# A change to a kernel

A Trainium2 kernel in raw Bass. Each change is traced through the code before it is run; then its result is given, and at the end why.

## The kernel

This version passes the check below. Parts that the changes do not touch are left out, as marked.

~~~python
from contextlib import ExitStack
import concourse.bass as bass
from concourse import mybir
F32 = mybir.dt.float32
BF16 = mybir.dt.bfloat16
F16 = mybir.dt.float16
U32 = mybir.dt.uint32
ALU = mybir.AluOpType
ACT = mybir.ActivationFunctionType
AX = mybir.AxisListType
P = 128
EPS = 1e-5
FIRST = 16
LAM_MAX = 0.9995
class Signal:
    def __init__(self, sem, per_batch, first=0):
        self.sem = sem
        self.per_batch = per_batch
        self.first = first
    def at(self, batch, n):
        return batch * self.per_batch + (n + self.first)
class BankUses:
    def __init__(self, uses, filled, read):
        self.uses = uses
        self.place = {u[0]: i for i, u in enumerate(uses)}
        assert len(self.place) == len(uses)
        self.filled = Signal(filled, len(uses))
        self.read = {r: Signal(s, sum(u[2] == r for u in uses), first=FIRST) for r, s in read.items()}
    def bank(self, name):
        return self.uses[self.place[name]][1]
    def wait_filled(self, eng, b, name):
        eng.wait_ge(self.filled.sem, self.filled.at(b, self.place[name] + 1))
    def wait_bank_free(self, eng, b, name):
        i = self.place[name]
        before = [u[0] for u in self.uses[:i] if u[1] == self.uses[i][1]]
        if before:
            self.wait_read(eng, b, before[-1])
    def wait_read(self, eng, b, name):
        i = self.place[name]
# ... lines 40 to 42 left out
    def wait_read_before(self, eng, b, name):
        i = self.place[name]
# ... lines 45 to 47 left out
        eng.wait_ge(self.read[reader].sem, self.read[reader].at(b, n))
    def wait_last_read(self, eng, b, bank):
        self.wait_read_before(eng, b, [u[0] for u in self.uses if u[1] == bank][-1])
    def wait_all_read(self, eng, b):
# ... lines 52 to 59 stand in the diff
        self.ssm_in, self.ssm_rates, self.ssm_parts = ssm_in, ssm_rates, ssm_parts
        self.ssm_step, self.ssm_gate, self.ssm_out = ssm_step, ssm_gate, ssm_out
        self.tile, self.mixture_out = tile, mixture_out
def mlp_tiles(experts, rows, shared):
# ... lines 64 to 74 left out
def build(nc, t, out):
    B, T, D = t["x"].shape
    TT = T // P
    HW = 512
    NH = T // HW
    TH = HW // P
    E = t["Wg0"].shape[1]
    HEADS = 16
    EF = D // HEADS
    DH = t["cs1"].shape[1]
    NS = t["A"].shape[1]
    BC = 3 * 2 * NS
    R0 = t["W2_0"].shape[1]
    R1 = t["W2_1"].shape[1]
    SH = t["W1_1"].shape[1] // R1 - E
    TILES = {"B": mlp_tiles(E, R0, 0), "D": mlp_tiles(E, R1, SH)}
    NT = {s: len(TILES[s]) for s in "BD"}
    VK = NH * EF
# ... lines 93 to 99 stand in the diff
            return ctx.enter_context(nc.sbuf_tensor(name, shape, dt))
        def sem(name):
            return ctx.enter_context(nc.semaphore(name))
        def signal(name, per_batch):
            return Signal(sem(name), per_batch)
        banks = [ctx.enter_context(nc.psum_tensor(f"bank{i}", [P, HW], F32)) for i in range(8)]
        Wk, Wq = sb("Wk", [P, D]), sb("Wq", [P, D])
        Wo = sb("Wo", [P, EF, D])
        cs1 = sb("cs1_w", [P, DH])
        cs2 = sb("cs2_w", [DH, P])
        Win, Wz, Wdt, Wout = (sb(n, [P, D]) for n in ("Win_w", "Wz_w", "Wdt_w", "Wout_w"))
        Wbc = sb("Wbc_w", [P, BC])
        SPLIT = {n: t[n].shape[1] for n in ("Wv", "W1_0", "W3_0", "W1_1", "W3_1")}
        Whi = {n: sb(f"{n}_hi", [P, m], F16) for n, m in SPLIT.items()}
        Wlo = {n: sb(f"{n}_lo", [P, m], F16) for n, m in SPLIT.items()}
        W1 = {"B": "W1_0", "D": "W1_1"}
        W3 = {"B": "W3_0", "D": "W3_1"}
        W2 = {s: sb(f"W2_{s}w", [P, NT[s], D]) for s in "BD"}
        Wgate = {"B": sb("Wg_0w", [P, E]), "D": sb("Wg_1w", [P, E])}
        gate_bias = sb("gate_bias", [P, E])
        cols = sb("cols", [P, 10])
        COL = {n: i for i, n in enumerate(("decay", "cs_b2", "cs_b1", "b_in", "bg", "bout", "convb", "bdt", "bbc"))}
# ... lines 122 to 130 stand in the diff
        ident16 = sb("ident16", [P, P], BF16)
        sel_bc = sb("sel_bc", [BC, 2 * NS, P], BF16)
        sel_gate = sb("sel_gate", [3 * E, E, P], BF16)
        expert_no = sb("expert_no", [P, TT, E])
        expert_i = sb("expert_i", [P, TT * E], U32)
        neg_half = sb("neg_half", [P, TT])
        eps_t = sb("eps_t", [P, TT])
# ... lines 138 to 144 stand in the diff
                ("out", "C", B - 1): x1, ("in", "D", B - 1): x1, ("norm", "D", B - 1): x0}
        stats_b = sb("stats_b", [P, TT, 6])
        mv_b, ve_b, rstd_b = sb("mv_b", [P, TT, 2]), sb("ve_b", [P, TT]), sb("rstd_b", [P, TT])
        upad = sb("upad", [P, T + 2])
        xs = sb("xs", [P, T])
        dt = sb("dt", [P, T])
        w = sb("w", [P, T])
        z = sb("z", [P, T])
        y = sb("y", [P, T])
        arena = sb("arena", [P, 10 * T])
        dA = arena[:, 0:4 * T].rearrange("p (r n) -> p r n", n=T)
        dBx = arena[:, 4 * T:6 * T].rearrange("p (r n) -> p r n", n=T)
        hst = arena[:, 6 * T:8 * T].rearrange("p (r n) -> p r n", n=T)
# ... lines 158 to 164 stand in the diff
        sp_abs, sp_log = prod[:, 0, :], prod[:, 1, :]
        bc_f, bc_r = arena[0:BC, 4 * T:5 * T], arena[0:BC, 5 * T:6 * T]
        hid, lam_th, lam, kT, qT = xs[0:DH, :], dt, w, z, y
        kv = arena[:, 4 * T:5 * T].rearrange("p (r n) -> p r n", n=HW)
        xA = arena[:, 5 * T:6 * T].bitcast(F16)
        qs = arena[:, 8 * T:10 * T].rearrange("p (r n) -> p r n", n=HW)
        S = arena[:, 0:EF * HW].rearrange("p (r n) -> p r n", n=HW)
        x_parts = {s: sb(f"x_parts{s}", [P, 2 * T], F16) for s in "BD"}
        x_parts["A"] = xA
        def parts_of(s, b):
            buf = x_parts[{("B", 0): "D", ("D", B - 1): "B"}.get((s, b), s) if isinstance(b, int) else s]
            return buf[:, 0:T], buf[:, T:2 * T]
# ... lines 177 to 180 left out
        XN = {"A": upad[:, 1:T + 1].rearrange("p (j d) -> p j d", d=D), "B": x0,
              "C": xs[:].rearrange("p (j d) -> p j d", d=D), "D": x4}
        def stream(role, s, b):
            usual = {"in": XIN, "out": XOUT, "norm": XN}[role][s]
# ... lines 185 to 199 stand in the diff
        g_idx = sb("g_idx", [P, TT, 8], U32)
        g_idf = sb("g_idf", [P, TT, 2])
        g_mx, g_sum, g_rs, g_den, g_rd = (sb(f"g_{n}", [P, TT]) for n in ("mx", "sum", "rs", "den", "rd"))
        g_parts = sb("g_parts", [P, TT, 3, E], BF16)
        gT = {s: sb(f"gT{s}", [3 * E, T], BF16) for s in "BD"}
        norm_uses = [("lnT0", 5, "act"), ("lnT1", 6, "act")]
        usesA = list(norm_uses)
# ... lines 207 to 215 left out
        usesC = list(norm_uses)
# ... lines 217 to 219 left out
        for s in range(NS + 2):
            for kind, n in (("B", s), ("C", s - 2)):
                if 0 <= n < NS:
# ... lines 223 to 227 left out
        def gate_first(s, k):
            if not 0 <= k < NH * NT[s]:
                return None
            h, i = divmod(k, NT[s])
# ... lines 232 to 234 left out
            return h * E + e
# ... lines 236 to 248 left out
        U = {}
        for s, uses in (("A", usesA), ("B", mixture_uses("B")), ("C", usesC), ("D", mixture_uses("D")),
                        ("PB", usesP), ("PD", usesP)):
            U[s] = BankUses(uses, sem(f"{s}_bank_filled"),
# ... lines 253 to 264 stand in the diff
        veps = {s: signal(f"{s}_var_eps_done", 1) for s in "ABCD"}
        rstd = {s: signal(f"{s}_rstd_done", 1) for s in "ABCD"}
        xn = {s: signal(f"{s}_normalised", TT) for s in "ABCD"}
        xT = {s: signal(f"{s}_norm_f32_moved", NH) for s in "ABD"}
# ... lines 269 to 277 left out
        c_dA, c_scan = signal("C_dA", NS), signal("C_scan", NS)
        c_sum, c_yz = signal("C_sum", NS - 1), signal("C_y_gated", 1)
        GATE_STEPS = {"B": 18, "D": 15}
        g_step = {s: signal(f"{s}_gate_steps", GATE_STEPS[s]) for s in "BD"}
        g_exp, g_done = ({s: signal(f"{s}_gate_{n}", 1) for s in "BD"} for n in ("exp", "parts"))
# ... lines 283 to 285 left out
        def wait_silu_slot(eng, s, b, k, done):
            if k >= RS[s]:
                U[s].wait_read(eng, b, f"b{k - RS[s]}")
                return
            o = OTHER[s]
            last = [j for j in range(NH * NT[o] - RS[o], NH * NT[o]) if j % RS[o] == k % RS[s]]
# ... lines 292 to 297 left out
        def wait_weights(eng, s):
            eng.wait_ge(s_w[s], 16 * N_W[s])
        def half(ap, h):
            return ap[:, h * HW:(h + 1) * HW]
# ... lines 302 to 316 left out
                e.tile(s, b, k, done)
            for h in range(NH):
                e.mixture_out(s, b, h, done)
        def norm_now(e, s, b):
# ... lines 321 to 331 stand in the diff
            n = NH * NT[s]
            first, last = A_FIRST, n - A_TAIL
            units = steady((first, last, VK + LAG), n)
            for k in range(n):
                mixture_step(e, s, b, k, done, before)
                if k == 0:
                    e.norm_transposed("A", a, done)
                if k == 1:
                    e.attention_start(a)
                for u in units.get(k, ()):
                    e.attention_step(a, u, done)
                if ahead and k == DOWN_LAG + NH:
                    e.stats(*ahead)
                if ahead and k == DOWN_LAG + NH + 2:
                    e.norm(*ahead)
                if k == last:
                    for h in range(NH):
                        e.attention_end(a, h)
                if k == last + 1:
                    e.stats(*prep)
                if k == last + 3:
                    e.norm(*prep)
                if k == last + 4:
                    e.norm_transposed(*prep, done)
# ... lines 356 to 358 left out
        def ssm_beside(e, c, s, b, done, prep, before, ahead):
            n = NH * NT[s]
            first, last = C_FIRST, n - C_TAIL[s]
            units = steady((first, last, 3 * (NS + 2)), n)
            for k in range(n):
                mixture_step(e, s, b, k, done, before)
                if k == 0:
                    e.norm_transposed("C", c, done)
                if k == 1:
                    e.ssm_in(c)
                if k == first - 4:
                    e.ssm_rates(c)
# ... lines 371 to 378 left out
                if k == last + 3:
                    e.stats(*prep)
                if k == last + 5:
                    e.norm(*prep)
                if k == last + 6:
                    e.norm_transposed(*prep, done)
                if k == last + 7:
                    e.logits(*prep)
                if ahead and k == last - 4:
                    e.stats(*ahead)
                if ahead and k == last - 2:
                    e.norm(*ahead)
            e.gates(*prep)
        def prepare(e, s, b, done):
            norm_now(e, s, b)
            e.norm_transposed(s, b, done)
            e.logits(s, b)
            e.gates(s, b)
        def counts(**n):
# ... lines 398 to 408 stand in the diff
                ssm_beside(e, i, "B", i + 1, counts(A=i + 2, B=i + 1, C=i, D=i, PB=i + 2, PD=i), ("D", i),
                           ("D", i - 1), ("A", i + 2))
                attention_beside(e, i + 2, "D", i, counts(A=i + 2, B=i + 2, C=i + 1, D=i, PB=i + 2, PD=i + 1),
                                 ("B", i + 2), ("B", i + 1), ("C", i + 1))
# ... lines 413 to 415 left out
            norm_now(e, "C", i + 1)
# ... lines 417 to 421 left out
        def nothing(*_):
# ... lines 423 to 425 left out
        def _(sp):
            xv = t["x"].rearrange("b (j p) d -> b p j d", p=P)
            ov = out.rearrange("b (j p) d -> b p j d", p=P)
            def load_x(b):
# ... lines 430 to 442 stand in the diff
            for j in range(per):
                rows = min(P, R0 - j * P)
                sp.dma_start(w2v[0:rows, :, j, :],
                             t["W2_0"][:, j * P:j * P + rows, :].rearrange("e r d -> r e d")).then_inc(s_w["B"], 16)
            for dst, n in ((Win, "Win"), (Wz, "Wz"), (Wdt, "Wdt"), (Wout, "Wout"), (Wbc, "Wbc"), (convw, "convw"), (A_sb, "A")):
                sp.dma_start(dst[:], t[n]).then_inc(s_w["C"], 16)
            for n in ("b_in", "bg", "bout", "convb", "bdt"):
                sp.dma_start(col[n], t[n]).then_inc(s_w["C"], 16)
            sp.dma_start(col["bbc"][0:BC], t["bbc"]).then_inc(s_w["C"], 16)
            sp.dma_start(Wgate["D"][:], t["Wg1"]).then_inc(s_w["D"], 16)
            sp.dma_start(gate_bias[:], t["gate_bias"]).then_inc(s_w["D"], 16)
            sp.dma_start(W2["D"][:], t["W2_1"].rearrange("e r d -> r e d")).then_inc(s_w["D"], 16)
            def next_x(b):
                sp.wait_ge(xl["B"].sem, xl["B"].at(b, 1))
                U["PB"].wait_filled(sp, b, "logits")
                load_x(b + 1)
            def store_x(b):
                U["D"].wait_read(sp, b, LAST_OUT)
                sp.dma_start(ov[b], x4[:, :, :]).then_inc(x_out.sem, 16)
            next_x(0)
            next_x(1)
            with sp.Fori(0, B - 3) as b:
                store_x(b)
                next_x(b + 2)
            for b in range(B - 3, B):
                store_x(b)
            sp.wait_ge(x_out.sem, x_out.at(B, 0))
        @block.gpsimd
# ... lines 471 to 498 stand in the diff
                pool.wait_ge(veps[s].sem, veps[s].at(b, 1))
                pool.tensor_tensor(rstd_b[:], ve_b[:], neg_half[:], ALU.pow).then_inc(rstd[s].sem, 1)
            def attention_step(b, u, done):
                k = u - 1
# ... lines 503 to 507 left out
                pool.tensor_tensor(qs[:, k % 4, :], half(qT, k // EF), S[:, k % EF, :], ALU.mult).then_inc(a_qs.sem, 1)
            def ssm_gate(b):
                add_state(b, NS - 1)
            def add_state(b, n):
# ... lines 512 to 514 left out
                pool.tensor_tensor(y[:], y[:], prod[:, n % 2, :], ALU.add).then_inc(c_sum.sem, 1)
            def ssm_step(b, u, done):
                s, part = divmod(u, 3)
                if part == 0 and 1 <= s - 3:
                    add_state(b, s - 3)
            def tile(s, b, step, done):
# ... lines 521 to 525 left out
                    return
                q = k // NT[s] * E + e
                U[s].wait_read(pool, b, f"g{q}")
                U[s].wait_read(pool, b, f"a{k}")
# ... lines 530 to 544 stand in the diff
            def filled(s, ins):
                ins.then_inc(U[s].filled.sem, 1)
            def product(bank, weight, c0, c1, s, b, h):
                hi, lo = Whi[weight][:, c0:c1], Wlo[weight][:, c0:c1]
# ... lines 549 to 552 left out
            def norm_transposed(s, b, done):
                u = NORM_U[s]
                wait_banks(pe, ("A", "C", "PB", "PD"), done_now(s, b, done))
                for h in range(NH):
                    bank = fill(u, b, f"lnT{h}")
                    for j in range(TH):
                        pe.wait_ge(xn[s].sem, xn[s].at(b, h * TH + j + 1))
                        last = pe.transpose(bank[:, j * P:(j + 1) * P], stream("norm", s, b)[:, h * TH + j, :], ident[:])
# ... lines 561 to 568 left out
            def transpose_out(s, b, h, acc):
                U[s].wait_read(pe, b, f"{acc}{h}")
                bank = fill(s, b, f"outT{h}")
                for j in range(TH):
                    last = pe.transpose(bank[:, j * P:(j + 1) * P], oT[s][:, h, j * P:(j + 1) * P], ident[:])
# ... lines 574 to 577 left out
            def value(b, k):
                f = k % EF
                filled("A", product(fill("A", b, f"v{k}"), "Wv", f * P, (f + 1) * P, "A", b, k // EF))
            def attention_start(b):
# ... lines 582 to 589 left out
                pe.wait_ge(xl["A"].sem, xl["A"].at(b, 1))
                for k in range(LAG):
                    value(b, k)
            def attention_step(b, u, done):
# ... lines 594 to 606 left out
            def attention_end(b, h):
                transpose_out("A", b, h, "o")
            def ssm_in(b):
# ... lines 610 to 613 left out
            def ssm_rates(b):
# ... lines 615 to 619 left out
            def ssm_step(b, u, done):
                s, part = divmod(u, 3)
# ... lines 622 to 658 left out
            def down_product(s, b, k, done):
# ... lines 660 to 664 left out
                if i == 0:
                    fill(s, b, f"y{h}")
                last = pe.matmul(banks[4][:], W2[s][0:rows, i, :], h_ring[0:rows, k % RH, :],
# ... lines 668 to 670 left out
            def tile(s, b, k, done):
# ... lines 672 to 682 left out
                if k < n:
                    h, i = divmod(k, NT[s])
                    _, _, rows, r0 = TILES[s][i]
                    filled(s, product(fill(s, b, f"a{k}", rows=rows), W1[s], r0, r0 + rows, s, b, h))
# ... lines 687 to 690 left out
                if 0 <= j < n:
                    h, i = divmod(j, NT[s])
                    _, _, rows, r0 = TILES[s][i]
                    filled(s, product(fill(s, b, f"b{j}", rows=rows), W3[s], r0, r0 + rows, s, b, h))
                if k >= DOWN_LAG:
                    down_product(s, b, k - DOWN_LAG, done)
            def mixture_out(s, b, h, done):
                if h == 0:
                    for u in ("A", "C", "PB", "PD"):
# ... lines 700 to 705 stand in the diff
                mixture_out=mixture_out, logits=logits, gates=nothing), pe)
        @block.scalar
# ... lines 708 to 721 stand in the diff
                return banks[U[s].bank(name)][0:rows, :]
            def norm_transposed(s, b, done):
                u = NORM_U[s]
                for h in range(NH):
# ... lines 726 to 731 left out
            def attention_start(b):
                for h in range(NH):
                    U["A"].wait_filled(act, b, f"cs{h}")
                    read("A", act.activation(half(hid, h), bank("A", f"cs{h}", DH), ACT.Tanh, bias=col["cs_b1"][0:DH]))
                for h in range(NH):
                    U["A"].wait_filled(act, b, f"k{h}")
                    read("A", act.activation(half(kT, h), bank("A", f"k{h}"), ACT.Copy, scale=down["Wv"]))
# ... lines 739 to 741 left out
                for h in range(NH):
                    U["A"].wait_filled(act, b, f"lam{h}")
                    ins = act.activation(half(lam_th, h), bank("A", f"lam{h}"), ACT.Tanh, bias=half_b2[:], scale=0.5)
                    read("A", ins)
            def attention_step(b, u, done):
# ... lines 747 to 751 left out
            def attention_end(b, h):
                if h == 0:
                    attention_step(b, VK + LAG, None)
            def ssm_in(b):
                for h in range(NH):
                    U["C"].wait_filled(act, b, f"u{h}")
                    read("C", act.activation(upad[:, 1 + h * HW:1 + (h + 1) * HW], bank("C", f"u{h}"), ACT.Identity,
# ... lines 759 to 762 left out
            def ssm_rates(b):
                act.wait_ge(c_conv.sem, c_conv.at(b, 3))
                act.activation(xs[:], conv[:], ACT.Silu).then_inc(c_xs.sem, 1)
                for h in range(NH):
                    U["C"].wait_filled(act, b, f"dt{h}")
                    act.activation(half(sp_abs, h), bank("C", f"dt{h}"), ACT.Abs, bias=col["bdt"]).then_inc(c_sp.sem, 1)
# ... lines 769 to 774 left out
                act.activation(sp_abs, sp_abs, ACT.Exp, scale=-1.0).then_inc(c_sp.sem, 1)
                act.wait_ge(c_sp.sem, c_sp.at(b, NH + 1))
                act.activation(sp_log, sp_abs, ACT.Ln, bias=1.0).then_inc(c_sp.sem, 1)
            def ssm_parts(b):
                act.wait_ge(c_r.sem, c_r.at(b, 1))
                for dst, rows, s in ((bc_parts, slice(2 * NS, 4 * NS), c_midc), (bc_mid, slice(4 * NS, 6 * NS), c_mid)):
                    act.copy(dst[rows, :], bc_r[rows, :]).then_inc(s.sem, 1)
            def decay(b, n):
                if n >= 4:
                    act.wait_ge(c_scan.sem, c_scan.at(b, n - 3))
                act.activation(dA[:, n % 4, :], dt[:], ACT.Exp, scale=A_sb[:, n:n + 1]).then_inc(c_dA.sem, 1)
            def ssm_step(b, u, done):
                s, part = divmod(u, 3)
                if u == 0:
                    act.wait_ge(c_dt.sem, c_dt.at(b, 1))
                    decay(b, 0)
                    decay(b, 1)
                elif part == 0 and s % 2 == 1 and s + 1 < NS:
                    decay(b, s + 1)
                    decay(b, s + 2)
            def ssm_out(b):
                for h in range(NH):
                    U["C"].wait_filled(act, b, f"o{h}")
                    read("C", act.activation(oT["C"][:, h, :], bank("C", f"o{h}"), ACT.Identity, bias=col["bout"]))
# ... lines 799 to 802 left out
            def gate_rows(s, b, q, done):
                if q >= RG:
                    k = max(k for k in range(NH * NT[s]) if gate_first(s, k) == q - RG + 1) - 1
# ... lines 806 to 810 left out
                read(s, act.copy(g_ring[:, q % RG, :], bank(s, f"g{q}")))
            def tile(s, b, k, done):
                if k == GATE_LAG:
                    U[s].wait_filled(act, b, "gT")
                    read(s, act.copy(gT[s][:], banks[U[s].bank("gT")].bitcast(BF16)[0:3 * E, :]))
# ... lines 816 to 818 left out
                if k < NH * NT[s]:
# ... lines 820 to 822 left out
                    read(s, act.activation(s_ring[0:rows, k % RS[s], :], bank(s, f"a{k}", rows), ACT.Silu,
                                           scale=down[W1[s]][0:rows]))
                h, i = divmod(k - DOWN_LAG, NT[s])
                if h >= 0 and i == NT[s] - 1:
# ... lines 827 to 832 stand in the diff
                mixture_out=nothing, logits=nothing, gates=gates), act)
        @block.vector
# ... lines 835 to 869 stand in the diff
                return banks[U[s].bank(name)][0:rows, :]
            BEFORE = {"B": "A", "C": "B", "D": "C"}
            def row_stats(s, b):
                x = stream("in", s, b)
# ... lines 874 to 877 left out
                for j in range(TT):
                    dve.bn_stats(stats_b[:, j, :], x[:, j, :]).then_inc(stats[s].sem, 1)
                for j in range(TT):
                    dve.wait_ge(stats[s].sem, stats[s].at(b, j + 1))
                    dve.sem_inc(s_turn_dve, 1)
                    dve.bn_aggr(mv_b[:, j, :], stats_b[:, j, :]).then_inc(mv[s].sem, 1)
            def norm(s, b):
                x = stream("in", s, b)
                if stream("norm", s, b) is x4:
                    dve.wait_ge(x_out.sem, x_out.at(b, 0))
                dve.wait_ge(mv[s].sem, mv[s].at(b, TT))
                dve.wait_ge(rstd[s].sem, rstd[s].at(b, 1))
                for j in range(TT):
                    dve.tensor_scalar(stream("norm", s, b)[:, j, :], x[:, j, :], mv_b[:, j, 0:1], rstd_b[:, j:j + 1],
                                      ALU.subtract, ALU.mult).then_inc(xn[s].sem, 1)
            def norm_transposed(s, b, done):
                if s != "C":
                    U[NORM_U[s]].wait_read(dve, b, f"lnT{NH - 1}")
                    dve.tensor_tensor(x_lo(s, b), normT(s, b), x_hi(s, b), ALU.subtract).then_inc(xl[s].sem, 1)
            def add_residual(s, b, h):
                U[s].wait_filled(dve, b, f"outT{h}")
                js = slice(h * TH, (h + 1) * TH)
                read(s, dve.tensor_tensor(stream("out", s, b)[:, js, :].rearrange("p j d -> p (j d)"),
                                          bank(s, f"outT{h}"),
                                          stream("in", s, b)[:, js, :].rearrange("p j d -> p (j d)"), ALU.add))
# ... lines 903 to 906 left out
                read("A", dve.tensor_tensor(kv[:, k % 2, :], bank("A", f"v{k}"), half(kT, k // EF), ALU.mult))
            def attention_start(b):
                for h in range(NH):
                    U["A"].wait_read(dve, b, f"lam{h}")
                    dve.tensor_scalar(half(lam, h), half(lam_th, h), lam_mul[:], lam_add[:],
                                      ALU.mult, ALU.add).then_inc(a_lin.sem, 1)
# ... lines 913 to 917 left out
            def attention_step(b, k, done):
# ... lines 919 to 927 left out
                dve.tensor_tensor_scan(S[:, f, :], half(lam, h), kv[:, k % 2, :],
                                       0.0 if h == 0 else S[:, f, HW - 1:HW], ALU.mult,
                                       ALU.add).then_inc(a_scan.sem, 1)
            def attention_end(b, h):
                add_residual("A", b, h)
            def ssm_in(b):
                U["C"].wait_read(dve, b, f"u{NH - 1}")
                dve.tensor_scalar(conv[:], upad[:, 1:T + 1], convw[:, 1:2], col["convb"], ALU.mult,
                                  ALU.add).then_inc(c_conv.sem, 1)
                for i in (0, 2):
                    dve.wait_ge(c_conv.sem, c_conv.at(b, 1 + i // 2))
                    dve.scalar_tensor_tensor(out=conv[:], in0=upad[:, i:T + i], scalar=convw[:, i:i + 1], in1=conv[:],
                                             op0=ALU.mult, op1=ALU.add).then_inc(c_conv.sem, 1)
            def ssm_rates(b):
                for h in range(NH):
                    dve.wait_ge(c_sp.sem, c_sp.at(b, h + 1))
                    read("C", dve.tensor_scalar(half(dt, h), bank("C", f"dt{h}"), col["bdt"], 0.0, ALU.add, ALU.max))
            def ssm_parts(b):
                dve.wait_ge(c_hi.sem, c_hi.at(b, 1))
                dve.tensor_tensor(bc_r, bc_f, bc_parts[:], ALU.subtract).then_inc(c_r.sem, 1)
                dve.wait_ge(c_sp.sem, c_sp.at(b, NH + 2))
                U["C"].wait_read(dve, b, f"dt{NH - 1}")
                dve.tensor_tensor(dt[:], dt[:], sp_log, ALU.add).then_inc(c_dt.sem, 1)
                dve.wait_ge(c_mid.sem, c_mid.at(b, 1))
                dve.tensor_tensor(bc_parts[4 * NS:6 * NS, :], bc_r[4 * NS:6 * NS, :], bc_mid[4 * NS:6 * NS, :],
                                  ALU.subtract).then_inc(c_lo.sem, 1)
                dve.wait_ge(c_dt.sem, c_dt.at(b, 1))
                dve.tensor_tensor(w[:], dt[:], xs[:], ALU.mult).then_inc(c_w.sem, 1)
            def ssm_step(b, u, done):
                s, part = divmod(u, 3)
# ... lines 958 to 965 left out
                        read("C", dve.tensor_tensor(half(dBx[:, s % 2, :], h), bank("C", f"B{s}_{h}"), half(w, h),
                                                    ALU.mult))
                if part == 1 and 0 <= s - 1 < NS:
# ... lines 969 to 973 left out
                    dve.tensor_tensor_scan(hst[:, n % 2, :], dA[:, n % 4, :], dBx[:, n % 2, :], 0.0, ALU.mult,
                                           ALU.add).then_inc(c_scan.sem, 1)
                if part == 2 and 0 <= s - 2:
# ... lines 977 to 980 left out
                    dst = y if n == 0 else prod[:, n % 2, :]
                    for h in range(NH):
                        U["C"].wait_filled(dve, b, f"C{n}_{h}")
                        read("C", dve.tensor_tensor(half(dst, h), bank("C", f"C{n}_{h}"), half(hst[:, n % 2, :], h),
                                                    ALU.mult))
            def ssm_gate(b):
                dve.wait_ge(c_sum.sem, c_sum.at(b, NS - 1))
                U["C"].wait_read(dve, b, f"z{NH - 1}")
                dve.tensor_tensor(w[:], y[:], z[:], ALU.mult).then_inc(c_yz.sem, 1)
# ... lines 990 to 992 left out
            def gates(s, b):
# ... lines 994 to 1013 left out
                dve.sem_inc(s_turn_dve, 1)
                for j in range(TT):
                    ins = dve.max(g_top[:, j, :], pick[:, j, :])
                step(ins)
                dve.sem_inc(s_turn_dve, 1)
                for j in range(TT):
# ... lines 1020 to 1022 left out
                step(dve.tensor_tensor(g_m[:], expert_no[:], bc(g_idf[:, :, 0]), ALU.is_equal))
                step(dve.tensor_tensor(g_r1[:], expert_no[:], bc(g_idf[:, :, 1]), ALU.is_equal))
                step(dve.tensor_tensor(g_m[:], g_m[:], g_r1[:], ALU.add))
                step(dve.tensor_tensor(g_ms[:], g_m[:], g_sc[:], ALU.mult))
                if s == "B":
                    step(dve.tensor_reduce(g_den[:], g_ms[:], AX.X, ALU.add))
                    step(dve.tensor_scalar(g_den[:], g_den[:], 1e-20, None, ALU.add))
                    step(dve.reciprocal(g_rd[:], g_den[:]))
                    step(dve.tensor_tensor(g_ms[:], g_ms[:], bc(g_rd[:]), ALU.mult))
                step(dve.tensor_copy(g_parts[:, :, 0, :], g_ms[:]))
                step(dve.tensor_tensor(g_r1[:], g_ms[:], g_parts[:, :, 0, :], ALU.subtract))
                step(dve.tensor_copy(g_parts[:, :, 1, :], g_r1[:]))
                dve.tensor_tensor(g_parts[:, :, 2, :], g_r1[:], g_parts[:, :, 1, :], ALU.subtract).then_inc(g_done[s].sem, 1)
                assert count[0] == GATE_STEPS[s], count
            def tile(s, b, step, done):
# ... lines 1038 to 1046 left out
                read(s, dve.scalar_tensor_tensor(out=h_ring[0:rows, k % RH, :], in0=bank(s, f"b{k}", rows),
                                                 scalar=down[W3[s]][0:rows], in1=s_ring[0:rows, k % RS[s], :],
                                                 op0=ALU.mult, op1=ALU.mult))
            def mixture_out(s, b, h, done):
                if s == "D":
# ... lines 1052 to 1057 stand in the diff
                mixture_out=mixture_out, logits=nothing, gates=gates), dve)
def kernel(**inputs):
    import numpy as np
    import concourse.bacc as bacc
    from concourse import mybir as mb
    from concourse.bass_utils import run_bass_kernel_spmd
    i = {k: np.asarray(v) for k, v in inputs.items()}
    H, EF = 16, 8
    D = 128
    def column(v):
        return v.reshape(-1, 1)
    def rows(v):
        return v.reshape(-1, v.shape[-1]).T
    bc = np.concatenate([i["L1_attn_Wb"], i["L1_attn_Wc"]], axis=1)
    bbc = np.concatenate([i["L1_attn_bb"], i["L1_attn_bc"]])
    v_t = i["L0_attn_v_w"].T.reshape(D, H, EF)
    o_t = i["L0_attn_o_w"].T.reshape(H, EF, D)
    t = {
        "x": i["L0_attn_x"],
        "Wk": i["L0_attn_k_w"].T, "Wq": i["L0_attn_q_w"].T,
        "Wv": np.repeat(v_t.transpose(0, 2, 1), EF, axis=2).reshape(D, -1),
        "Wo": np.repeat(o_t, EF, axis=0),
        "cs1": i["L0_attn_cs_w1"].T, "cs2": np.repeat(i["L0_attn_cs_w2"].T, EF, axis=1),
        "cs_b1": column(i["L0_attn_cs_b1"]), "cs_b2": column(np.repeat(i["L0_attn_cs_b2"], EF)),
        "decay": column(i["L0_attn_decay_params"]),
        "Wg0": i["L0_ffn_Wg"].T, "W1_0": rows(i["L0_ffn_W1"]), "W3_0": rows(i["L0_ffn_W3"]),
# ... lines 1084 to 1089 left out
        "Wg1": i["L1_ffn_gate_w"].T, "gate_bias": np.repeat(i["L1_ffn_gate_bias"].reshape(1, -1), D, axis=0),
        "W1_1": np.concatenate([rows(i["L1_ffn_w1"]), i["L1_ffn_sw1"].T], axis=1),
        "W3_1": np.concatenate([rows(i["L1_ffn_w3"]), i["L1_ffn_sw3"].T], axis=1),
        "W2_1": np.concatenate([i["L1_ffn_w2"].transpose(0, 2, 1), i["L1_ffn_sw2"].T.reshape(2, D, D)], axis=0),
# ... lines 1094 to 1104 left out
~~~

## The check

Each version is built for the chip and then run in the instruction-level simulator with its race detector on. The run must end, and the outputs must be finite and agree with the reference within bounds. A version can fail by a data race, a semaphore race, a deadlock, NaN or inf, wrong values, a read of memory that it has not written, or a refusal by the build. The simulator fills memory that was never written with NaN and refuses most reads of bytes that still belong to an earlier tile. The race detector takes semaphore waits and drains, with what follows from them, as order. Queue order serves between TensorE's matmuls and transposes, except in the row-tile case below; on another engine it does not order a compute instruction's write after an earlier compute instruction's read, whatever the distance. It also counts as data races, when nothing orders them, two engines on one PSUM bank and 32-partition quadrant, reads included; two matmuls from different row tiles of one tiling mode into one bank and quadrant; and two Pool instructions in which different Q7 cores both read or both write the same 16 partitions, the cores being counted from each operand's start partition. A wait on an engine's compute instruction covers its earlier compute instructions. Most reads of SBUF or PSUM bytes last written under another tensor's name are refused, padding included.

## Change 1, to the kernel above

~~~diff
--- before.py
+++ after.py
@@ -52,8 +52,10 @@
         for s in self.read.values():
             eng.wait_ge(s.sem, s.at(b, 0))
 class Steps:
-    def __init__(self, stats, norm, norm_transposed, attention_start, attention_step, attention_end, ssm_in, ssm_rates,
+    def __init__(self, start, weights_peak, weights_scale, weights_split, loaded, stats, norm, norm_transposed, attention_start, attention_step, attention_end, ssm_in, ssm_rates,
                  ssm_parts, ssm_step, ssm_gate, ssm_out, tile, mixture_out, logits, gates):
+        self.start, self.weights_peak, self.weights_scale = start, weights_peak, weights_scale
+        self.weights_split, self.loaded = weights_split, loaded
         self.stats, self.norm, self.norm_transposed, self.logits, self.gates = stats, norm, norm_transposed, logits, gates
         self.attention_start, self.attention_step = attention_start, attention_step
         self.attention_end = attention_end
@@ -93,7 +95,7 @@
     LAG = 2
     GATE_LAG, SECOND_LAG, DOWN_LAG = 2, 3, 5
     A_FIRST, A_TAIL = 5, 7
-    C_FIRST, C_TAIL = 8, {"B": 9, "D": 8}
+    C_FIRST, C_TAIL = 9, {"B": 9, "D": 8}
     ctx = ExitStack()
     with ctx:
         def sb(name, shape, dt=F32):
@@ -122,9 +124,10 @@
         col = {n: cols[:, i:i + 1] for n, i in COL.items()}
         convw = sb("convw_w", [P, 3])
         A_sb = sb("A_w", [P, NS])
-        wmax, wmin, wabs, wtop = (sb(n, [P, len(SPLIT)]) for n in ("wmax", "wmin", "wabs", "wtop"))
+        wpeak, wfloor, wtop = (sb(n, [P, len(SPLIT)]) for n in ("wpeak", "wfloor", "wtop"))
         wexp, wscale, winv = (sb(n, [P, len(SPLIT)], U32) for n in ("wexp", "wscale", "winv"))
         place = {n: i for i, n in enumerate(SPLIT)}
+        GROUPS = (slice(0, 1), slice(1, len(SPLIT)))
         up = {n: wscale[:, i:i + 1].bitcast(F32) for n, i in place.items()}
         down = {n: winv[:, i:i + 1].bitcast(F32) for n, i in place.items()}
         ident = sb("ident", [P, P])
@@ -138,7 +141,9 @@
         tb = sb("tanh_base", [P, 1])
         lam_mul, lam_add = sb("lam_mul", [P, 1]), sb("lam_add", [P, 1])
         half_b2 = sb("half_b2", [P, 1])
-        x0, x1, x2, x3, x4 = (sb(f"x{i}", [P, TT, D]) for i in range(5))
+        x0, x3, x4 = (sb(f"x{i}", [P, TT, D]) for i in (0, 3, 4))
+        x12 = sb("x12", [P, 2 * TT, D])
+        x1, x2 = x12[:, 0:TT, :], x12[:, TT:2 * TT, :]
         XIN = {"A": x0, "B": x1, "C": x2, "D": x3}
         XOUT = {"A": x1, "B": x2, "C": x3, "D": x4}
         ENDS = {("out", "A", 0): x3, ("in", "B", 0): x3,
@@ -158,7 +163,14 @@
         prod = arena[:, 8 * T:10 * T].rearrange("p (r n) -> p r n", n=T)
         bc_parts = sb("bc_parts", [BC, T], BF16)
         bc_mid = sb("bc_mid", [BC, T], BF16)
-        oT_mix = sb("oT_mix", [P, NH, HW])
+        RS = {"B": 6, "D": 5}
+        RG, RH = 3, 4
+        slots = max(RS.values())
+        mix_arena = sb("mix_arena", [P, slots + RH + RG + NH, HW])
+        s_ring = mix_arena[:, 0:slots, :]
+        h_ring = mix_arena[:, slots:slots + RH, :]
+        g_ring = mix_arena[:, slots + RH:slots + RH + RG, :]
+        oT_mix = mix_arena[:, slots + RH + RG:, :]
         oT = {"A": arena[:, 6 * T:7 * T].rearrange("p (r n) -> p r n", n=HW)}
         oT.update({"C": oT["A"], "B": oT_mix, "D": oT_mix})
         conv = y
@@ -185,15 +197,13 @@
             return ENDS.get((role, s, b), usual) if isinstance(b, int) else usual
         def normT(s, b):
             return stream("norm", s, b)[:, :, :].rearrange("p j d -> p (j d)")
-        at, stage = 0, {}
-        for n, m in SPLIT.items():
-            stage[n] = arena[:, at:at + m]
-            at += m
-        RS = {"B": 6, "D": 5}
-        RG, RH = 3, 4
-        s_ring = sb("s_ring", [P, max(RS.values()), HW])
-        h_ring = sb("h_ring", [P, RH, HW])
-        g_ring = sb("g_ring", [P, RG, HW])
+        flat = mix_arena[:, :, :].rearrange("p r n -> p (r n)")
+        stage = {"Wv": x4[:, :, :].rearrange("p j d -> p (j d)"),
+                 "W3_1": x12[:, :, :].rearrange("p j d -> p (j d)")[:, 0:SPLIT["W3_1"]]}
+        at = 0
+        for n in ("W1_0", "W3_0", "W1_1"):
+            stage[n] = flat[:, at:at + SPLIT[n]]
+            at += SPLIT[n]
         g_lg, g_e, g_sc, g_sel, g_m, g_ms, g_r1 = (sb(f"g_{n}", [P, TT, E]) for n in
                                                    ("lg", "e", "sc", "sel", "m", "ms", "r1"))
         g_top = sb("g_top", [P, TT, 8])
@@ -253,12 +263,13 @@
                             {"act": sem(f"{s}_bank_read_act"), "dve": sem(f"{s}_bank_read_dve")})
         NORM_U = {"A": "A", "B": "PB", "C": "C", "D": "PD"}
         s_w = {n: sem(f"loaded_weights_{n}") for n in "ABCD"}
-        s_st = sem("staged_weights")
-        s_cons, s_cons0 = sem("constants_ready"), sem("zeros_ready")
+        s_st = {n: sem(f"staged_{n}") for n in SPLIT}
+        s_cons, s_cons0, s_ident = sem("constants_ready"), sem("zeros_ready"), sem("ident_ready")
         s_turn_dve, s_turn_pool = sem("dve_wait_passed"), sem("pool_wait_passed")
         s_base, s_lamc = sem("tanh_decay_ready"), sem("decay_scalars_ready")
-        s_wm, s_wt, s_ws, s_hi, s_lo = (sem(n) for n in ("weight_maxima", "weight_max_of_all", "weight_scales",
-                                                         "weight_hi_parts", "weight_lo_parts"))
+        s_wm, s_wf, s_wt, s_ws, s_hi, s_lo = (sem(n) for n in (
+            "weight_maxima", "weight_floors", "weight_max_of_all", "weight_scales", "weight_hi_parts",
+            "weight_lo_parts"))
         x_in, x_out = signal("x_loaded", 16), Signal(sem("x_stored"), 16, first=16)
         stats = {s: signal(f"{s}_stats_done", TT) for s in "ABCD"}
         mv = {s: signal(f"{s}_mean_var_done", TT) for s in "ABCD"}
@@ -321,11 +332,25 @@
             e.stats(s, b)
             e.norm(s, b)
         def attention_alone(e, a, done):
-            norm_now(e, "A", a)
+            e.start()
+            e.weights_peak("Wv")
+            e.stats("A", a)
+            e.weights_scale(0)
+            e.norm("A", a)
+            e.weights_split("Wv")
+            e.loaded("A")
             e.norm_transposed("A", a, done)
             e.attention_start(a)
+            mixtures = list(SPLIT)[1:]
             for u in range(VK + LAG):
                 e.attention_step(a, u, done)
+                if u < len(mixtures):
+                    e.weights_peak(mixtures[u])
+                if u == len(mixtures) + 1:
+                    e.weights_scale(1)
+                i, odd = divmod(u - len(mixtures) - 3, 2)
+                if not odd and 0 <= i < len(mixtures):
+                    e.weights_split(mixtures[i])
             for h in range(NH):
                 e.attention_end(a, h)
         def attention_beside(e, a, s, b, done, prep, before, ahead):
@@ -398,11 +423,14 @@
             return n
         def program(e, eng):
             attention_alone(e, 0, counts(A=0, C=0, PB=0, PD=0, B=0, D=0))
+            e.loaded("B")
             prepare(e, "B", 0, counts(A=1, C=0, PB=0, PD=0))
             norm_now(e, "A", 1)
             attention_beside(e, 1, "B", 0, counts(A=1, B=0, C=0, D=0, PB=1, PD=0), ("B", 1), None, None)
             mixture_rest(e, "B", 0, counts(A=2, B=0, C=0, D=0, PB=2, PD=0))
+            e.loaded("C")
             norm_now(e, "C", 0)
+            e.loaded("D")
             ssm_beside(e, 0, "B", 1, counts(A=2, B=1, C=0, D=0, PB=2, PD=0), ("D", 0), None, ("A", 2))
             attention_beside(e, 2, "D", 0, counts(A=2, B=2, C=1, D=0, PB=2, PD=1), ("B", 2), ("B", 1), ("C", 1))
             with eng.Fori(1, B - 2) as i:
@@ -430,13 +458,17 @@
                 sp.dma_start(x0[:, :, :], xv[b]).then_inc(x_in.sem, 16)
             sp.sem_inc(x_out.sem, x_out.first)
             load_x(0)
-            for n in SPLIT:
-                sp.dma_start(stage[n], t[n]).then_inc(s_st, 16)
-            for dst, n in ((Wk, "Wk"), (Wq, "Wq"), (cs1, "cs1"), (cs2, "cs2"), (Wo, "Wo")):
+            def load_stage(*names):
+                for n in names:
+                    sp.dma_start(stage[n], t[n]).then_inc(s_st[n], 16)
+            load_stage("Wv")
+            for dst, n in ((cs1, "cs1"), (Wk, "Wk"), (Wq, "Wq"), (cs2, "cs2")):
                 sp.dma_start(dst[:], t[n]).then_inc(s_w["A"], 16)
             for n in ("decay", "cs_b2"):
                 sp.dma_start(col[n], t[n]).then_inc(s_w["A"], 16)
             sp.dma_start(col["cs_b1"][0:DH], t["cs_b1"]).then_inc(s_w["A"], 16)
+            sp.dma_start(Wo[:], t["Wo"]).then_inc(s_w["A"], 16)
+            load_stage("W1_0", "W3_0", "W1_1", "W3_1")
             sp.dma_start(Wgate["B"][:], t["Wg0"]).then_inc(s_w["B"], 16)
             per = -(-R0 // P)
             w2v = W2["B"][:, :, :].rearrange("p (e j) d -> p e j d", j=per)
@@ -471,28 +503,36 @@
         def _(pool):
             for s in "BD":
                 pool.sem_inc(m_sg[s].sem, 1)
-            zeroed = (ident, ident16, sel_bc, sel_gate)
-            for m in zeroed:
-                pool.memset(m[:], 0.0).then_inc(s_cons0, 1)
-            pool.memset(neg_half[:], -0.5)
-            pool.memset(eps_t[:], EPS)
-            pool.memset(upad[:, 0:1], 0.0)
-            pool.memset(upad[:, T + 1:T + 2], 0.0)
-            pool.iota(expert_i[:], pattern=[[0, TT], [1, E]], base=0, channel_multiplier=0).then_inc(s_cons0, 1)
-            pool.wait_ge(s_cons0, len(zeroed) + 1)
-            pool.tensor_copy(expert_no[:, :, :].rearrange("p a b -> p (a b)"), expert_i[:]).then_inc(s_cons, 1)
-            for m in (ident, ident16):
-                pool.affine_select(out=m[:], in_=m[:], compare_op=ALU.not_equal, fill=1.0, base=0,
+            pool.memset(ident[:], 0.0).then_inc(s_cons0, 1)
+            pool.memset(neg_half[:], -0.5).then_inc(s_cons0, 1)
+            pool.memset(eps_t[:], EPS).then_inc(s_cons0, 1)
+            pool.wait_ge(s_cons0, 3)
+            pool.affine_select(out=ident[:], in_=ident[:], compare_op=ALU.not_equal, fill=1.0, base=0,
+                               pattern=[[-1, P]], channel_multiplier=1).then_inc(s_ident, 1)
+            def loaded(s):
+                if s != "A":
+                    return
+                zeroed = (ident16, sel_bc, sel_gate)
+                for m in zeroed:
+                    pool.memset(m[:], 0.0).then_inc(s_cons0, 1)
+                pool.memset(upad[:, 0:1], 0.0)
+                pool.memset(upad[:, T + 1:T + 2], 0.0)
+                pool.iota(expert_i[:], pattern=[[0, TT], [1, E]], base=0, channel_multiplier=0).then_inc(s_cons0, 1)
+                pool.wait_ge(s_cons0, 3 + len(zeroed) + 1)
+                pool.tensor_copy(expert_no[:, :, :].rearrange("p a b -> p (a b)"), expert_i[:]).then_inc(s_cons, 1)
+                pool.affine_select(out=ident16[:], in_=ident16[:], compare_op=ALU.not_equal, fill=1.0, base=0,
                                    pattern=[[-1, P]], channel_multiplier=1).then_inc(s_cons, 1)
-            done = 0
-            for m, rows in ((sel_bc, 2 * NS), (sel_gate, E)):
-                for part in range(3):
-                    pool.affine_select(out=m[:], in_=m[:], compare_op=ALU.not_equal, fill=1.0, base=-part * rows,
-                                       pattern=[[-1, rows], [0, P]], channel_multiplier=1).then_inc(s_cons, 1)
-                    done += 1
-                    pool.wait_ge(s_cons, 3 + done)
-            pool.wait_ge(s_wm, 2 * len(SPLIT) + 2)
-            pool.partition_all_reduce(wtop[:], wabs[:], P, bass.bass_isa.ReduceOp.max).then_inc(s_wt, 1)
+                done = 0
+                for m, rows in ((sel_bc, 2 * NS), (sel_gate, E)):
+                    for part in range(3):
+                        pool.affine_select(out=m[:], in_=m[:], compare_op=ALU.not_equal, fill=1.0, base=-part * rows,
+                                           pattern=[[-1, rows], [0, P]], channel_multiplier=1).then_inc(s_cons, 1)
+                        done += 1
+                        pool.wait_ge(s_cons, 2 + done)
+            def weights_scale(g):
+                pool.wait_ge(s_wf, g + 1)
+                pool.partition_all_reduce(wtop[:, GROUPS[g]], wfloor[:, GROUPS[g]], P,
+                                          bass.bass_isa.ReduceOp.max).then_inc(s_wt, 1)
             def inverse_deviation(s, b):
                 pool.wait_ge(mv[s].sem, mv[s].at(b, TT))
                 pool.tensor_tensor(ve_b[:], mv_b[:, :, 1], eps_t[:], ALU.add).then_inc(veps[s].sem, 1)
@@ -530,15 +570,21 @@
                 slot = s_ring[0:rows, k % RS[s], :]
                 pool.tensor_tensor(slot, slot, g_ring[0:rows, q % RG, :], ALU.mult).then_inc(m_sg[s].sem, 1)
             program(Steps(
+                start=nothing, weights_peak=nothing, weights_scale=weights_scale, weights_split=nothing, loaded=loaded,
                 stats=inverse_deviation, norm=nothing, norm_transposed=nothing, attention_start=nothing, attention_step=attention_step,
                 attention_end=nothing, ssm_in=nothing, ssm_rates=nothing, ssm_parts=nothing, ssm_step=ssm_step,
                 ssm_gate=ssm_gate, ssm_out=nothing, tile=tile, mixture_out=nothing, logits=nothing, gates=nothing), pool)
         @block.tensor
         def _(pe):
-            pe.wait_ge(s_cons, 9)
-            for s in "ABCD":
+            def loaded(s):
                 wait_weights(pe, s)
-            pe.wait_ge(s_lo, len(SPLIT))
+                if s == "A":
+                    pe.wait_ge(s_ident, 1)
+                if s == "B":
+                    pe.wait_ge(s_cons, 8)
+                parts = {"A": "Wv", "B": "W3_0", "D": "W3_1"}
+                if s in parts:
+                    pe.wait_ge(s_lo, place[parts[s]] + 1)
             def fill(s, b, name, cols=HW, rows=P):
                 U[s].wait_bank_free(pe, b, name)
                 return banks[U[s].bank(name)][0:rows, 0:cols]
@@ -700,6 +746,7 @@
                         U[u].wait_all_read(pe, done[u])
                 transpose_out(s, b, h, "y")
             program(Steps(
+                start=nothing, weights_peak=nothing, weights_scale=nothing, weights_split=nothing, loaded=loaded,
                 stats=nothing, norm=nothing, norm_transposed=norm_transposed, attention_start=attention_start,
                 attention_step=attention_step, attention_end=attention_end, ssm_in=ssm_in, ssm_rates=ssm_rates,
                 ssm_parts=nothing, ssm_step=ssm_step, ssm_gate=nothing, ssm_out=ssm_out, tile=tile,
@@ -708,14 +755,17 @@
         def _(act):
             for s in U:
                 act.sem_inc(U[s].read["act"].sem, FIRST)
-            for s in "AC":
-                wait_weights(act, s)
-            act.activation(tb[:], col["decay"], ACT.Tanh, scale=0.5).then_inc(s_base, 1)
-            act.mul(half_b2[:], col["cs_b2"], 0.5).then_inc(s_base, 1)
-            act.wait_ge(s_base, 2)
-            act.wait_ge(s_ws, 5)
-            for n in SPLIT:
+            def start():
+                wait_weights(act, "A")
+                act.activation(tb[:], col["decay"], ACT.Tanh, scale=0.5).then_inc(s_base, 1)
+                act.mul(half_b2[:], col["cs_b2"], 0.5).then_inc(s_base, 1)
+                act.wait_ge(s_base, 2)
+            def weights_split(n):
+                act.wait_ge(s_ws, 3 if n == "Wv" else 6)
                 act.activation(Whi[n][:], stage[n], ACT.Copy, scale=up[n]).then_inc(s_hi, 1)
+            def loaded(s):
+                if s == "C":
+                    wait_weights(act, s)
             def read(s, ins):
                 ins.then_inc(U[s].read["act"].sem, 1)
             def bank(s, name, rows=P):
@@ -827,6 +877,7 @@
                     U[s].wait_filled(act, b, f"y{h}")
                     read(s, act.copy(oT[s][:, h, :], bank(s, f"y{h}")))
             program(Steps(
+                start=start, weights_peak=nothing, weights_scale=nothing, weights_split=weights_split, loaded=loaded,
                 stats=nothing, norm=nothing, norm_transposed=norm_transposed, attention_start=attention_start,
                 attention_step=attention_step, attention_end=attention_end, ssm_in=ssm_in, ssm_rates=ssm_rates,
                 ssm_parts=ssm_parts, ssm_step=ssm_step, ssm_gate=nothing, ssm_out=ssm_out, tile=tile,
@@ -835,35 +886,38 @@
         def _(dve):
             for s in U:
                 dve.sem_inc(U[s].read["dve"].sem, FIRST)
-            for s in "ACD":
-                wait_weights(dve, s)
-            dve.wait_ge(s_cons, 9)
-            dve.wait_ge(s_base, 2)
-            dve.tensor_scalar(lam_mul[:], tb[:], 0.05, 0.05, ALU.mult, ALU.add).then_inc(s_lamc, 1)
-            dve.tensor_scalar(lam_add[:], tb[:], 0.55, 0.55, ALU.mult, ALU.add).then_inc(s_lamc, 1)
-            dve.wait_ge(s_st, 16 * len(SPLIT))
-            for i, n in enumerate(SPLIT):
-                dve.tensor_reduce(wmax[:, i:i + 1], stage[n], AX.X, ALU.max).then_inc(s_wm, 1)
-                dve.tensor_reduce(wmin[:, i:i + 1], stage[n], AX.X, ALU.min).then_inc(s_wm, 1)
-            dve.wait_ge(s_wm, 2 * len(SPLIT))
-            dve.scalar_tensor_tensor(out=wabs[:], in0=wmin[:], scalar=-1.0, in1=wmax[:], op0=ALU.mult,
-                                     op1=ALU.max).then_inc(s_wm, 1)
-            dve.wait_ge(s_wm, 2 * len(SPLIT) + 1)
-            dve.tensor_scalar(wabs[:], wabs[:], 1e-30, None, ALU.max).then_inc(s_wm, 1)
-            dve.wait_ge(s_wt, 1)
-            dve.tensor_scalar(wexp[:], wtop[:].bitcast(U32), 0x7F800000, None, ALU.bitwise_and).then_inc(s_ws, 1)
-            dve.wait_ge(s_ws, 1)
-            TOP = 12
-            dve.tensor_scalar(wscale[:], wexp[:], -1.0, float((254 + TOP) << 23), ALU.mult, ALU.add).then_inc(s_ws, 1)
-            dve.tensor_scalar(winv[:], wexp[:], float(TOP << 23), None, ALU.subtract).then_inc(s_ws, 1)
-            dve.wait_ge(s_ws, 3)
-            dve.wait_ge(s_lamc, 2)
-            dve.sem_inc(s_ws, 2)
-            for i, n in enumerate(SPLIT):
-                dve.wait_ge(s_hi, i + 1)
+            def weights_peak(n):
+                i = place[n]
+                dve.wait_ge(s_st[n], 16)
+                dve.tensor_reduce(wpeak[:, i:i + 1], stage[n], AX.X, ALU.max,
+                                  apply_absolute_value=True).then_inc(s_wm, 1)
+            def weights_scale(g):
+                TOP = 12
+                own = GROUPS[g]
+                dve.wait_ge(s_wm, own.stop)
+                dve.tensor_scalar(wfloor[:, own], wpeak[:, own], 1e-30, None, ALU.max).then_inc(s_wf, 1)
+                dve.wait_ge(s_wt, g + 1)
+                dve.tensor_scalar(wexp[:, own], wtop[:, own].bitcast(U32), 0x7F800000, None,
+                                  ALU.bitwise_and).then_inc(s_ws, 1)
+                dve.wait_ge(s_ws, 3 * g + 1)
+                dve.tensor_scalar(wscale[:, own], wexp[:, own], -1.0, float((254 + TOP) << 23), ALU.mult,
+                                  ALU.add).then_inc(s_ws, 1)
+                dve.tensor_scalar(winv[:, own], wexp[:, own], float(TOP << 23), None, ALU.subtract).then_inc(s_ws, 1)
+                dve.wait_ge(s_ws, 3 * g + 3)
+            def weights_split(n):
+                dve.wait_ge(s_hi, place[n] + 1)
                 dve.scalar_tensor_tensor(out=Wlo[n][:], in0=stage[n], scalar=up[n], in1=Whi[n][:], op0=ALU.mult,
                                          op1=ALU.subtract).then_inc(s_lo, 1)
-            dve.wait_ge(s_lo, len(SPLIT))
+            def loaded(s):
+                wait_weights(dve, s)
+                if s == "A":
+                    dve.wait_ge(s_base, 2)
+                    dve.tensor_scalar(lam_mul[:], tb[:], 0.05, 0.05, ALU.mult, ALU.add).then_inc(s_lamc, 1)
+                    dve.tensor_scalar(lam_add[:], tb[:], 0.55, 0.55, ALU.mult, ALU.add).then_inc(s_lamc, 1)
+                    dve.wait_ge(s_lamc, 2)
+                if s == "B":
+                    dve.wait_ge(s_cons, 8)
+                    dve.wait_ge(s_lo, len(SPLIT))
             def read(s, ins):
                 ins.then_inc(U[s].read["dve"].sem, 1)
             def bank(s, name, rows=P):
@@ -1052,6 +1106,8 @@
                     dve.wait_ge(x_out.sem, x_out.at(b, 0))
                 add_residual(s, b, h)
             program(Steps(
+                start=nothing, weights_peak=weights_peak, weights_scale=weights_scale, weights_split=weights_split,
+                loaded=loaded,
                 stats=row_stats, norm=norm, norm_transposed=norm_transposed, attention_start=attention_start,
                 attention_step=attention_step, attention_end=attention_end, ssm_in=ssm_in, ssm_rates=ssm_rates,
                 ssm_parts=ssm_parts, ssm_step=ssm_step, ssm_gate=ssm_gate, ssm_out=ssm_out, tile=tile,
~~~

### Trace

1. The hunks in order.
- `Steps`: five new entries. `C_FIRST` goes from 8 to 9.
- `wpeak`, `wfloor`, `wtop` replace four tensors; `GROUPS` is new.
- `x1`, `x2` become halves of `x12`; the rings and `oT_mix` become slices of `mix_arena`.
- Staging moves from `arena` to `x4`, `x12` and `mix_arena`.
- Semaphores: one `s_st` per weight, plus `s_ident` and `s_wf`.
- `attention_alone` and `program` interleave the preparation with work.
- SP: DMA order. Pool: constants are split into an early part and `loaded("A")`.
- PE, Act and DVE: preamble waits move into `start`, `weights_*` and `loaded`.

2. Shapes. `Wv` is `np.repeat(..., EF, axis=2)`, giving 16*8*8 = 1024 columns. `S` takes EF*HW = 4096 columns, and `kv` starts at 4T as two HW slots, so T = 1024, NH = 2, TT = 8. `x4` flattened is TT*D = 1024 columns and matches `Wv` exactly. `x12` has 2048 columns. `mix_arena` has (6+4+3+2)*512 = 7680 columns for `W1_0`, `W3_0` and `W1_1`. E and R0 are not printed, so this total cannot be formed. The rings keep their old sizes, so SBUF use hardly moves.

3. Constants on Pool. `ident`, `neg_half` and `eps_t` each increment `s_cons0`, giving 3, and `pool.wait_ge(s_cons0, 3)` precedes the select. In `loaded("A")` three memsets and the iota make 7, equal to `3 + len(zeroed) + 1`. `s_cons` gets the copy (1), the `ident16` select (2) and six selects (8). The waits `2 + done` run 3 to 8, and PE and DVE wait for 8. Do the `upad` edge memsets, which carry no increment, reach the DVE convolution? They precede the iota, whose increment Pool waits for before the `s_cons` chain, and DVE waits 8 in `loaded("B")`, before `ssm_in(0)`. The DVE norm of A writes columns 1 to T; the memsets touch 0 and T+1. No shared bytes.

4. Does PE use `ident16` or the selectors before that wait? In `attention_alone` the printed transposes use `ident`, covered by `s_ident`. Gate work comes after `e.loaded("B")`. Some PE attention lines are left out.

5. Group 0 on DVE. `weights_peak("Wv")` waits `s_st["Wv"]` at 16 and makes `s_wm` 1. `weights_scale(0)` waits `own.stop` = 1, writes `wfloor[:, 0:1]`, `s_wf` = 1, and waits `s_wt` >= 1. Pool meets `stats` first: it needs `mv` at TT, which DVE issued earlier in `row_stats`. Then it reduces and `s_wt` = 1. DVE brings `s_ws` to 1, waits, then 3. Act waits 3 and makes `s_hi` = 1; DVE waits for that and makes `s_lo` = 1. No cycle. Act's `start` waits only for DMAs, which SP issues without a wait in front.

6. Group 1. Peaks come at u = 0, 1, 2, 3, so `s_wm` = 5, equal to `own.stop`. At u = 5 DVE sets `s_wf` = 2 and waits `s_wt` >= 2. Pool reaches this after its step 5, where k = 4. The DVE step scans its own k, so scan 4 is issued before. `s_ws` goes 4, wait at 3*1+1 = 4, then 6; Act's wait is 6. The two groups use different columns, so a late read by Act of `wscale[:, 0]` meets no write.

7. Splits. `divmod(u - 7, 2)` with an even result gives u = 7, 9, 11, 13 for i = 0 to 3; at u = 1 the quotient is -3 and is rejected. VK + LAG = 18 trips cover them all. DVE at u = 7 waits `s_hi` >= 2, made by Act at its own u = 7. Can Act's step 7 need a later DVE step? The o bank of half 0 needs `qs` of k = 7, issued by Pool at u = 8 after DVE step 7. Act's closing call `attention_step(b, VK + LAG, None)` reads half 1 after the loop, so half 0 presumably falls near u = 10. Act's step lines are left out; none of the dependencies printed points forward in u. At u = 13 the last split makes `s_hi` = `s_lo` = 5.

8. Reuse of `mix_arena`. PE waits only `s_lo` >= 3 in `loaded("B")`, while `W1_1` staging may lie under ring bytes. Could Act write `s_ring` or `g_ring` while DVE still reads `W1_1`? DVE waits `s_lo` for `len(SPLIT)` = 5 in its own `loaded("B")` before the norm of B 0. PE `norm_transposed` waits on that norm's `xn`, Act waits on PE's fill of `a0`, and only then writes the ring. `s_hi` was waited by DVE before each low part, so Act's reads are covered too. The suspicion closes at `dve.wait_ge(s_lo, len(SPLIT))`.

9. Reuse of `x4` and `x12`. The output of A 0 goes to `x3` through `ENDS`, and the norm of A to `upad`. The first write of `x2` is the output of B 0, of `x1` the output of A 1, of `x4` the norm of D 0. All are DVE writes after the wait for 5. `stream(...) is x4` still holds, since `x4` stays a tensor of its own. Slices of `x12` and `mix_arena` keep one tensor name each.

10. `arena` is no longer filled by staging. Does a read meet unwritten bytes? `kv`, `S`, `qs` and `oT["A"]` are written before their printed reads, and the first scan starts from 0.0. `bc_f` lies where `kv` was written; its writing line is left out.

11. Weight waits. `s_w["A"]` keeps 5 + 2 + 1 = 8 DMAs. PE waits B, C and D at the matching `loaded`. Act waits A in `start` and C before `ssm_in(0)`. DVE reads `gate_bias` only for D, after `loaded("D")`. PE waits `s_lo` 1 for `Wv`, 3 for `W3_0`, 5 for `W3_1`: each covers the parts used. `lam_mul` and `lam_add` are read only by DVE, after `s_lamc` >= 2.

12. Operand legality and arithmetic. `apply_absolute_value=True` with a max gives max |w|, equal to the old max(-min, max). Exponents are multiples of 2^23, so -wexp + (266 << 23) is exact in the fp32 arithmetic that the Trainium skill's VectorE page describes. The all-reduce now takes slices of 1 and 4 columns, with all 128 partitions from 0. The Trainium skill does not say whether that library call limits slices; both are element-aligned and contiguous in a row.

13. `C_FIRST` = 9 moves `ssm_rates` to k = 5 and the units to k = 9, alike on all engines through the shared function. Rates still follow `ssm_in` at k = 1. C waits use the counts of its own bank list, and no constant depends on 8 in the printed lines.

14. Semaphores grow by 4 + 1 + 1 = 6.

15. No fault was found. The riskiest new access is Act's first ring write over staged `W1_1`; it closes at `dve.wait_ge(s_lo, len(SPLIT))` through `xn`, PE's fill and Act's wait. What remains open is the staged width and the library call on slices. The forecast is a pass.

Verdict before the run: it passes the check (chance of passing: 83 in 100).

### Result

The version passed the check.

## Why change 1 passed

A near version failed with a data race:

~~~text
RaceCondition: Single-core race (core 0)
READ(eps_t) without proper synchronization with prior op WRITE(eps_t) which is Pool instruction #7, but this READ is only synchronized with Pool instructions through #5.
Prior Instruction I-138 :  PL Memset out=[dt.float32@eps_t_set:[[8, 128], [1, 8]]] mode=Const constant=925353388 
Current Instruction I-144 :  PL TensorTensor wait:S[A_mean_var_done]>=8 out=[dt.float32@ve_b_set:[[8, 128], [1, 8]]] in=[dt.float32@mv_b_set+1:[[16, 128], [2, 8]], dt.float32@eps_t_set:[[8, 128], [1, 8]]] op=AluOpType.add  update:S[A_var_eps_done]++1
~~~

From that version to this one:

~~~diff
--- before.py
+++ after.py
@@ -505,7 +505,7 @@
                 pool.sem_inc(m_sg[s].sem, 1)
             pool.memset(ident[:], 0.0).then_inc(s_cons0, 1)
-            pool.memset(neg_half[:], -0.5)
-            pool.memset(eps_t[:], EPS)
-            pool.wait_ge(s_cons0, 1)
+            pool.memset(neg_half[:], -0.5).then_inc(s_cons0, 1)
+            pool.memset(eps_t[:], EPS).then_inc(s_cons0, 1)
+            pool.wait_ge(s_cons0, 3)
             pool.affine_select(out=ident[:], in_=ident[:], compare_op=ALU.not_equal, fill=1.0, base=0,
                                pattern=[[-1, P]], channel_multiplier=1).then_inc(s_ident, 1)
@@ -519,5 +519,5 @@
                 pool.memset(upad[:, T + 1:T + 2], 0.0)
                 pool.iota(expert_i[:], pattern=[[0, TT], [1, E]], base=0, channel_multiplier=0).then_inc(s_cons0, 1)
-                pool.wait_ge(s_cons0, len(zeroed) + 2)
+                pool.wait_ge(s_cons0, 3 + len(zeroed) + 1)
                 pool.tensor_copy(expert_no[:, :, :].rearrange("p a b -> p (a b)"), expert_i[:]).then_inc(s_cons, 1)
                 pool.affine_select(out=ident16[:], in_=ident16[:], compare_op=ALU.not_equal, fill=1.0, base=0,
~~~

The easiest place to break is Pool's early read of `eps_t`. In the old kernel, the memsets of `neg_half` and `eps_t` carried no increment, but the iota behind them did. Pool then waited `len(zeroed) + 1` = 5 before any statistics, and a wait on an engine's compute instruction covers its earlier compute instructions. After the change, the iota and its wait sit in `loaded("A")`, after `e.stats("A", a)`, where Pool adds `eps_t`.

This version keeps the order with `pool.memset(eps_t[:], EPS).then_inc(s_cons0, 1)` and `pool.wait_ge(s_cons0, 3)`. Only Pool's three memsets can supply that count so early.

The near version waited for 1, which the `ident` memset alone meets. Its message names memset I-138, Pool #7, against TensorTensor I-144, synchronized only through #5, likely the `ident` memset. I-144's wait on `A_mean_var_done` orders it after DVE work, not after that memset. The rule comes from the message and the stated check: Pool's queue position alone did not order this read after the write.

`neg_half` needs no count of its own: the `pow` waits on `veps`, whose add comes later than that memset. The later wait grew with the two new increments, from 5 to `3 + len(zeroed) + 1` = 7.

On a chip. No chip run of this version is shown, and a pass in the simulator leaves that open.

The trace in hindsight. The forecast was right, but the trace reached the deciding line only in part. Step 3 counts `s_cons0` to 3 and says the wait "precedes the select". It never follows `eps_t` to its read in `stats`, and step 15 ranks ring reuse over staged `W1_1` as riskiest.

One statement is false. Step 5: "Act's `start` waits only for DMAs"; `start` also has `act.wait_ge(s_base, 2)`, met by Act's own two instructions, so no cycle follows.

Step 7 guesses at Act's left-out step lines, step 10 leaves the write of `bc_f` open, and step 11's claim on `gate_bias` rests partly on left-out lines of `gates`. The result settles, for the check, the staged widths and `partition_all_reduce` on slices. The message's `eps_t` shape confirms TT = 8.

To carry over. When a preamble is split and its wait moves behind later work, list the instructions without an increment that the old wait covered, and check that each early Pool read still has a wait covering its Pool write.
